# A change to a kernel

A Trainium2 kernel in raw Bass. Each change is traced through the code before it is run; then its result is given, and at the end why.

## The inputs

The reference program's inputs, by name, type and shape:

~~~text
x: float32 [8, 128, 128]
ctx_1024: float32 [8, 128, 128]
L0_attn_in_proj_w: float32 [512, 128]
L0_attn_conv_w: float32 [256, 1, 4]
L0_attn_conv_bias: float32 [256]
L0_attn_x_proj_w: float32 [40, 256]
L0_attn_dt_proj_w: float32 [256, 8]
L0_attn_dt_proj_bias: float32 [256]
L0_attn_A_log: float32 [256, 16]
L0_attn_D_skip: float32 [256]
L0_attn_convb_w: float32 [256, 1, 4]
L0_attn_convb_bias: float32 [256]
L0_attn_x_proj_b_w: float32 [40, 256]
L0_attn_dt_proj_b_w: float32 [256, 8]
L0_attn_dt_proj_b_bias: float32 [256]
L0_attn_A_b_log: float32 [256, 16]
L0_attn_D_b_skip: float32 [256]
L0_attn_out_proj_w: float32 [128, 256]
L0_xattn_Wq: float32 [128, 128]
L0_xattn_Wk: float32 [128, 128]
L0_xattn_Wv: float32 [128, 128]
L0_xattn_Wo: float32 [128, 128]
L0_ffn_gate_w: float32 [128, 8]
L0_ffn_w1: float32 [8, 128, 512]
L0_ffn_w2: float32 [8, 512, 128]
~~~

## The kernel

This version passes the check below. Parts that the changes do not touch are left out, as marked.

~~~python
from contextlib import ExitStack
import concourse.bass as bass
from concourse import mybir
F32 = mybir.dt.float32
BF16 = mybir.dt.bfloat16
U32 = mybir.dt.uint32
ALU = mybir.AluOpType
ACT = mybir.ActivationFunctionType
AX = mybir.AxisListType
P = 128
BANK = 512
EPS = 1e-5
def decoder_layer_kernel(nc, x, ctx_1024, in_proj_w, conv_w, conv_bias, x_proj_w, dt_proj_w, dt_proj_bias,
                         A_log, D_skip, convb_w, convb_bias, x_proj_b_w, dt_proj_b_w, dt_proj_b_bias,
                         A_b_log, D_b_skip, out_proj_w, Wq, Wk, Wv, Wo, gate_w, w1, w2, out):
    B, S, D = x.shape
    T = B * S
    TH = T // 2
    HB = B // 2
    DI = in_proj_w.shape[0] // 2
    NH = DI // P
    N = A_log.shape[1]
    R = dt_proj_w.shape[1]
    K = conv_w.shape[2]
    PAD = K - 1
    SP = S + 2 * PAD
    B3, C0, DT0 = 3 * N, 64, 96
    XM = DT0 + R
    VB = 6
    HEADS = 16
    DH = D // HEADS
    GH = 4
    CH = 8
    E = gate_w.shape[1]
    F = w1.shape[2]
    FC = F // P
    CAP = 160
    HC = CAP // 2
    SLOTS = E * CAP
    ST = SLOTS // P
    SCALE = float(DH) ** -0.5
    assert S == P and D == P and TH == BANK and NH == 2 and CH * S == 2 * BANK
    d_slots = nc.dram_tensor("dispatched_tokens", (SLOTS + T, D), F32).ap()
    d_expert = nc.dram_tensor("expert_outputs", (SLOTS + P, D), F32).ap()
    with ExitStack() as ctx:
        def sb(name, shape, dt=F32):
            return ctx.enter_context(nc.sbuf_tensor(name, shape, dt))
        def sem(name):
            return ctx.enter_context(nc.semaphore(name))
        bank = ctx.enter_context(nc.psum_tensor("bank", [P, 8, BANK], F32))
# ... lines 51 to 56 left out
        wqkvo = early[:, 512:1024].rearrange("p (n d) -> p n d", n=4)
        wout = early[:, 1024:1280]
        xproj = early[0:R + 2 * N, 1280:1792].rearrange("p (a d) -> p a d", a=2)
# ... lines 60 to 64 left out
        dtw = sb("dtw", [P, 2, NH, XM])
# ... lines 66 to 71 left out
        woutT = sb("woutT", [P, NH, D])
        xprojT = sb("xprojT", [P, 2, NH, XM])
        dtT = sb("dtT", [P, 2, NH, P])
        qkvoT = sb("qkvoT", [P, 4, D])
        diag_d = sb("diag_d", [P, 2, NH, P])
        sel = sb("sel", [B3, N, P], BF16)
        uT = sb("uT", [P, 2, NH, T])
# ... lines 79 to 86 left out
        delta = sb("delta", [P, 2, NH, T])
        du = uT
        arena = sb("arena", [P, 12, T])
        head_mask = sb("head_mask", [P, GH])
        k_maskT = sb("k_maskT", [P, B, GH, S])
        k_flat = k_maskT[:, :, :, :].rearrange("p b j k -> p (b j k)")
        v_ext = sb("v_ext", [P, B, HEADS, DH + 1])
        x1 = x_tok
        x2 = ctx_tok
        stats = sb("stats", [P, B, 6])
        moments = sb("moments", [P, B, 2])
        rstd = sb("rstd", [P, B])
        neg_half = sb("neg_half", [P, B])
        soft = [[(arena[:, 3 * h, :], arena[:, 3 * h + 1, :], arena[:, 3 * h + 2, :]) for h in range(NH)],
                [(k_flat[:, 2 * T * h:2 * T * h + T], k_flat[:, 2 * T * h + T:2 * T * h + 2 * T],
                  k_flat[:, 2 * T * h:2 * T * h + T]) for h in range(NH)]]
        rmax = sb("rmax", [P, 2, CH])
        rinv = sb("rinv", [P, HEADS])
        route = sb("route", [P, 3, B, E])
        route_b = sb("route_b", [P, 8, B])
        zeros = sb("zeros", [P, D])
# ... lines 108 to 117 left out
        ctxT = arena[:, 10, :]
        dA = [[arena[:, 2 * (g % 2) + h, :] for h in range(NH)] for g in range(2)]
        dBx = [[arena[:, 4 + 2 * (g % 2) + h, :] for h in range(NH)] for g in range(2)]
        hs = [[arena[:, 8 + 2 * (g % 2) + h, :] for h in range(NH)] for g in range(2)]
        rests = soft_t[0:2 * N, :]
        y_rest = arena[:, 0, 0:BANK]
        yzT = arena[:, 4:6, :]
        res1 = arena[:, 8, :].rearrange("p (b d) -> p b d", b=B)
        x1T = arena[:, 9, :]
        qT = arena[:, 10, :]
        prob = [arena[:, c, :].rearrange("p (h k) -> p h k", h=CH) for c in range(2)]
        probT = [arena[:, 2 + c, :].rearrange("p (h k) -> p h k", h=CH) for c in range(2)]
        attn = arena[:, 6, :].rearrange("p (b d) -> p b d", b=B)
        attnT = arena[:, 7, :].rearrange("p (b d) -> p b d", b=B)
        res2 = arena[:, 8, :].rearrange("p (b d) -> p b d", b=B)
        x2T = arena[:, 9, :]
        xe = arena[:, 0:2, :].rearrange("p a t -> p (a t)")[:, 0:SLOTS].rearrange("p (j d) -> p j d", j=ST)
# ... lines 135 to 142 left out
        def col(vec, h):
            return vec_cols[:, NH * vec + h:NH * vec + h + 1]
        x_in, win_in, small_in, wout_in = sem("x_in"), sem("win_in"), sem("small_in"), sem("wout_in")
        conv_w_in, small_gp_in = sem("conv_w_in"), sem("small_gp_in")
        ctx_in, attn_w_in, moe_w_in = sem("ctx_in"), sem("attn_w_in"), sem("moe_w_in")
# ... lines 148 to 150 left out
        ident_ok, consts_ok, dtw_ok, pads_ok = sem("ident_ok"), sem("consts_ok"), sem("dtw_ok"), sem("pads_ok")
# ... lines 152 to 157 left out
        dA_ok, dBx_ok, scanned = sem("dA_ok"), sem("dBx_ok"), sem("scanned")
        turned, acc_ok, part_ok, added = sem("turned"), sem("acc_ok"), sem("y_part_ok"), sem("added")
        var_ok, rstd_ok, x1_ok, x2_ok = sem("var_ok"), sem("rstd_ok"), sem("x1_ok"), sem("x2_ok")
        exp_ok = sem("exp_ok")
        gate_d, gate_exp, route_mask = sem("gate_shifted"), sem("gate_exp"), sem("route_mask")
        slots_ok, zero_ok, dispatched, xe_in = sem("slots_ok"), sem("zero_ok"), sem("dispatched"), sem("xe_in")
        eo_out, gathered, y_ok, stored = sem("eo_out"), sem("gathered"), sem("y_ok"), sem("stored")
        plan = [("xT0", 0), ("xT1", 1), ("winT", 2), ("wkT0", 3)]
        plan += [(f"xi{h}{th}", 2 * h + th) for h in range(NH) for th in range(2)]
        plan += [("u0_0", 4), ("u0_1", 5), ("xproj", 6), ("dtw", 7), ("wkT1", 0), ("woutT", 1), ("qkvo", 2)]
        plan += [("z00", 3), ("z01", 6), ("z10", 7), ("z11", 0), ("x0_0", 2), ("x0_1", 3), ("c0", 7)]
        plan += [(f"d0{h}{th}", 2 * h + th) for h in range(NH) for th in range(2)]
        plan += [("skip0_0", 7), ("skip0_1", 4), ("skip0_2", 5), ("y_rest", 6), ("u1_0", 0), ("u1_1", 1)]
# ... lines 171 to 175 left out
        plan += [("o0", 4), ("o1", 5), ("k0", 0), ("k1", 1), ("v0", 2), ("v1", 3)]
        plan += [("x1T0", 6), ("x1T1", 7), ("q0", 4), ("q1", 5)]
        plan += [("s0", 0, 2)]
        for i in range(1, 2 * B + 6):
            if i < 2 * B:
                plan += [(f"s{i}", 2 * (i % 2), 2)]
            if i <= 2 * B:
                plan += [(f"pT{i - 1}", 4, 2)]
            if i % 2 == 1 and 3 <= i < 2 * B + 3:
                plan += [(f"av{i // 2 - 1}", 6)]
            if i % 2 == 0 and 4 <= i < 2 * B + 4:
                plan += [(f"oT{i // 2 - 2}", 7)]
            if i % 2 == 1 and 5 <= i < 2 * B + 5:
                plan += [(f"wo{i // 2 - 2}", 7)]
        plan += [("x2T0", 4), ("x2T1", 5), ("logits", 6), ("count", 7), ("xeT0", 0), ("xeT1", 1), ("xeT2", 2)]
# ... lines 191 to 193 left out
        where, before, holder, uses = {}, {}, [None] * 8, [0] * 8
# ... lines 195 to 203 left out
        def wait_read(eng, name):
            i, n = where[name]
            eng.wait_ge(read[i], n + 1)
        def to_fill(pe, name):
            for old in before[name]:
                wait_read(pe, old)
            return bank[:, where[name][0], :]
        def filled(name, last):
            last.then_inc(full[where[name][0]], 1)
        def to_read(eng, name):
            i, n = where[name]
            eng.wait_ge(full[i], n + 1)
            return bank[:, i, :]
        def was_read(name, last):
            last.then_inc(read[where[name][0]], 1)
        SOFT_STEPS = ((9, 11), (10, 12), (13, 14), (14, 15))
        def half(th):
            return slice(TH * th, TH * th + TH)
        def group(g):
            return slice(HB * g, HB * g + HB)
        def tiles(ap, n):
            return ap.rearrange("p (a c) -> p a c", a=n)
# ... lines 226 to 263 left out
        def _(gp):
            steps = [0]
            def link(ins):
                steps[0] += 1
                ins.then_inc(pool, 1)
                gp.wait_ge(pool, steps[0])
# ... lines 270 to 278 left out
            gp.memset(xT[:, :, PAD + S:SP], 0.0).then_inc(pads_ok, 1)
            gp.memset(dtw[:, :, :, 0:DT0], 0.0).then_inc(dtw_ok, 1)
            gp.memset(xi[:, :, :, 0:PAD], 0.0).then_inc(pads_ok, 1)
            gp.memset(xi[:, :, :, PAD + S:SP], 0.0).then_inc(pads_ok, 1)
            gp.memset(xprojT[:, :, :, :], 0.0).then_inc(xpad_ok, 1)
            gp.memset(zeros[:, :], 0.0).then_inc(consts_ok, 1)
            gp.memset(v_ext[:, :, :, DH:DH + 1], 1.0).then_inc(consts_ok, 1)
            gp.memset(neg_half[:, :], -0.5).then_inc(consts_ok, 1)
            gp.memset(ones[:, :], 1.0).then_inc(consts_ok, 1)
            link(gp.memset(tri[:, :], 1.0))
            gp.affine_select(out=tri[:, :], in_=tri[:, :], compare_op=ALU.is_ge, fill=0.0, base=0,
                             pattern=[[1, P]], channel_multiplier=-1).then_inc(consts_ok, 1)
            gp.iota(rev_e[:, :, :], pattern=[[0, B], [-1, E]], base=E, channel_multiplier=0,
                    allow_small_or_imprecise_dtypes=True).then_inc(consts_ok, 1)
            gp.iota(dump[:, :], pattern=[[S, B]], base=SLOTS, channel_multiplier=1,
                    allow_small_or_imprecise_dtypes=True).then_inc(consts_ok, 1)
            def weigh_u(dr, h):
                gp.wait_ge(delta_ok, NH * dr + h + 1)
                for th in range(2):
                    wait_read(gp, f"u{dr}_{th}")
                gp.wait_ge(silu_ok, dr + 1)
                gp.wait_ge(u_used, dr + 1)
                gp.tensor_tensor(du[:, dr, h, :], delta[:, dr, h, :], uT[:, dr, h, :], ALU.mult).then_inc(du_ok, 1)
            def dbx_step(g, slot, dr, restarts=False):
                gp.wait_ge(b_sb, g + 1)
                for h in range(NH):
                    if not isinstance(g, int) or g >= 2:
                        gp.wait_ge(scanned, NH * (g - 2) + h + 1)
                    if restarts:
                        edge = (S - 1) * dr
                        link(gp.memset(tiles(dA[slot][h], B)[:, :, edge:edge + 1], 0.0))
                    gp.tensor_tensor(dBx[slot][h], du[:, dr, h, :], b_row[:, slot, :], ALU.mult).then_inc(dBx_ok, 1)
            for h in range(NH):
                weigh_u(0, h)
# ... lines 313 to 320 left out
            with gp.Fori(1, N // 2, 1) as i:
                for j in range(2):
                    dbx_step(N + 2 * i + j, j, 1)
            def rstds(norm):
                for g in range(2):
                    gp.wait_ge(var_ok, B * norm + HB * g + HB)
                    link(gp.tensor_scalar(rstd[:, group(g)], moments[:, group(g), 1], EPS, None, ALU.add))
                    gp.tensor_tensor(rstd[:, group(g)], rstd[:, group(g)], neg_half[:, group(g)],
                                     ALU.pow).then_inc(rstd_ok, 1)
            rstds(0)
            rstds(1)
            gp.wait_ge(zero_ok, 32)
            gp.wait_ge(slots_ok, 1)
            for b in range(B):
                gp.indirect_dma_start(d_slots, bass.IndirectOffsetOnAxis(slot_u[:, b:b + 1], 0),
                                      x2[:, b, :], None).then_inc(dispatched, 16)
            gp.wait_ge(slots_ok, 2)
            gp.wait_ge(eo_out, 16 * (E // 2))
# ... lines 339 to 343 left out
        def _(sc):
            def evacuate(name, dst, rearranged=lambda ap: ap, func=ACT.Copy, **how):
                was_read(name, sc.activation(dst, rearranged(to_read(sc, name)), func, **how))
            evacuate("xT1", xT[:, group(1), PAD:PAD + S], lambda ap: tiles(ap, HB))
# ... lines 348 to 354 left out
            def silu_u(dr):
                for th in range(2):
                    evacuate(f"u{dr}_{th}", uT[:, dr, 0, half(th)], func=ACT.Silu, bias=col(dr, 0))
                sc.wait_ge(conv_ok, dr + 1)
                sc.activation(uT[:, dr, 1, :], u_pre[:, dr, :], ACT.Silu, bias=col(dr, 1)).then_inc(silu_ok, 1)
            wait_read(sc, "xproj")
            silu_u(0)
            evacuate("qkvo", qkvoT[:, :, :], lambda ap: tiles(ap, 4))
            for h in range(NH):
                for th in range(2):
                    evacuate(f"z{h}{th}", szT[:, h, half(th)], func=ACT.Silu)
            def copy_rows(dr, th):
                sc.activation(rows[C0:XM, half(th)], to_read(sc, f"x{dr}_{th}")[C0:XM, :],
                              ACT.Copy).then_inc(dt_rows_ok, 1)
            def copy_c(dr):
                evacuate(f"c{dr}", c_col[:, dr, :, :], lambda ap: tiles(ap[:, 0:B * N], B))
            def abs_relu(dr, h, th):
                e, relu, _ = soft[dr][h]
                name = f"d{dr}{h}{th}"
                sc.activation(e[:, half(th)], to_read(sc, name), ACT.Abs, bias=col(2 + dr, h)).then_inc(act, 1)
                evacuate(name, relu[:, half(th)], func=ACT.Relu, bias=col(2 + dr, h))
            def exp_abs(dr, h):
                e = soft[dr][h][0]
                sc.wait_ge(act, 2 * NH * dr + 2 * h + 2)
                sc.activation(e, e, ACT.Exp, scale=-1.0).then_inc(soft_in, 1)
            def log_one_plus(dr, h):
                e, _, ln = soft[dr][h]
                sc.wait_ge(soft_in, 2 * NH * dr + NH)
                if dr:
                    sc.wait_ge(e_used, NH * dr + h + 1)
                sc.activation(ln, e, ACT.Ln, bias=1.0).then_inc(soft_in, 1)
# ... lines 386 to 398 left out
            def y_parts(g, n, slot, dr):
                sc.wait_ge(turned, 4 * g + 4)
                if not isinstance(g, int) or g >= 2:
                    sc.wait_ge(added, g - 1)
                for b in range(VB, B):
                    at = DI * (b - VB)
                    last = sc.activation(y_part[:, slot, at:at + DI], bank[:, 5, at:at + DI], ACT.Copy,
                                         scale=c_col[:, dr, b, bass.ds(n, 1)])
                last.then_inc(part_ok, 1)
            def scan_step(g, n, slot, dr):
                sc.wait_ge(b_bc, g + 1)
                if not isinstance(g, int) or g >= 2:
                    sc.wait_ge(dBx_ok, NH * (g - 1))
                sc.activation(b_row[:, slot, :], bank[:, 0:2, :].rearrange("p a t -> p (a t)"),
                              ACT.Copy).then_inc(b_sb, 1)
                inner = slice(1 - dr, S - dr)
                for h in range(NH):
                    if not isinstance(g, int) or g >= 2:
                        sc.wait_ge(scanned, NH * (g - 2) + h + 1)
                    sc.activation(tiles(dA[slot][h], B)[:, :, inner], tiles(delta[:, dr, h, :], B)[:, :, inner],
                                  ACT.Exp, scale=a_neg[:, dr, h, bass.ds(n, 1)]).then_inc(dA_ok, 1)
# ... lines 420 to 454 left out
                    last = sc.activation(k_maskT[:, group(g), j, :], src, ACT.Copy, scale=head_mask[:, j:j + 1])
                was_read(f"k{g}", last)
            for g in range(2):
                evacuate(f"v{g}", v_ext[:, group(g), :, 0:DH].rearrange("p b h e -> p (b h) e"),
                         lambda ap: tiles(ap, HB * HEADS))
            evacuate("x1T1", x1T[:, half(1)])
            for g in range(2):
                evacuate(f"q{g}", qT[:, half(g)])
            for i in range(2 * B + 1):
                if i < 2 * B:
                    wait_read(sc, f"s{i}")
                    sc.activation(prob[i % 2], prob[i % 2], ACT.Exp, scale=SCALE).then_inc(exp_ok, 1)
                if i >= 1:
                    c = i - 1
                    to_read(sc, f"pT{c}")
                    was_read(f"pT{c}", sc.activation(probT[c % 2].rearrange("p h k -> p (h k)"),
                                                     bank[:, 4:6, :].rearrange("p a t -> p (a t)"), ACT.Copy))
            evacuate("x2T1", x2T[:, half(1)])
            sc.wait_ge(gate_d, 1)
            sc.activation(route[:, 1, :, :], route[:, 0, :, :], ACT.Exp).then_inc(gate_exp, 1)
            evacuate("xeT0", xeT[:, 0:BANK])
            evacuate("xeT2", xeT[:, 2 * BANK:SLOTS], lambda ap: ap[:, 0:SLOTS - 2 * BANK])
# ... lines 477 to 484 left out
        def _(pe):
            def turn(dst, src):
                return pe.transpose(dst, src, ident[0:src.shape[0], 0:src.shape[0]])
            def turn_group(name, sources):
                dst = to_fill(pe, name)
                for n, src in enumerate(sources):
                    last = turn(dst[0:src.shape[1], src.shape[0] * n:src.shape[0] * (n + 1)], src)
                filled(name, last)
# ... lines 493 to 504 left out
            def project_in(name, c, th):
                dst = to_fill(pe, name)
                filled(name, pe.matmul(dst, winT[:, c, :], xT[:, group(th), PAD:PAD + S], start=True, stop=True))
# ... lines 508 to 510 left out
            def conv(dr):
                wait_read(pe, f"wkT{dr}")
                for th in range(2):
                    dst = to_fill(pe, f"u{dr}_{th}")
                    for k in range(K):
                        off = k if dr == 0 else 2 * PAD - k
                        last = pe.matmul(dst, wkT[:, dr, k, :], xT[:, group(th), off:off + S],
                                         start=(k == 0), stop=(k == K - 1))
                    filled(f"u{dr}_{th}", last)
# ... lines 520 to 522 left out
            RX = R + 2 * N
# ... lines 524 to 531 left out
            pe.wait_ge(wout_in, 16)
            turn_group("woutT", [wout[:, P * h:P * h + P] for h in range(NH)])
            pe.wait_ge(attn_w_in, 64)
            turn_group("qkvo", [wqkvo[:, n, :] for n in range(4)])
            for h in range(NH):
                for th in range(2):
                    project_in(f"z{h}{th}", NH + h, th)
            def project_rows(dr, th):
                wait_read(pe, f"u{dr}_{th}")
                pe.wait_ge(silu_ok, dr + 1)
                dst = to_fill(pe, f"x{dr}_{th}")
                for h in range(NH):
                    last = pe.matmul(dst[0:XM, :], xprojT[:, dr, h, :], uT[:, dr, h, half(th)],
                                     start=(h == 0), stop=(h == NH - 1))
                filled(f"x{dr}_{th}", last)
            def turn_c(dr):
                pe.wait_ge(dt_rows_ok, 2 * dr + 2)
                dst = to_fill(pe, f"c{dr}")
                for b in range(B):
                    last = pe.transpose(dst[:, N * b:N * b + N], rows[C0:C0 + N, S * b:S * b + S],
                                        ident[C0:C0 + N, C0:C0 + N])
                filled(f"c{dr}", last)
            def project_delta(dr, h, th):
                pe.wait_ge(dt_rows_ok, 2 * dr + th + 1)
                dst = to_fill(pe, f"d{dr}{h}{th}")
                filled(f"d{dr}{h}{th}", pe.matmul(dst, dtT[DT0:XM, dr, h, :], rows[DT0:XM, half(th)],
                                                  start=True, stop=True))
# ... lines 559 to 584 left out
            def to_all(dr, n, done):
                for th in range(2):
                    last = pe.matmul(bank[:, th, :], sel[:, bass.ds(n, 1), :].rearrange("p a m -> p (a m)"),
                                     parts[:, dr, half(th)], start=True, stop=True)
                last.then_inc(done, 1)
            def add_part(g, slot):
                pe.wait_ge(part_ok, g + 1)
                return pe.matmul(bank[:, 6, :], ident[:, :], y_part[:, slot, :], start=False, stop=False,
                                 skip_group_check=True)
# ... lines 594 to 653 left out
            for g in range(2):
                turn_group(f"ctxT{g}", [ctx_tok[:, b, :] for b in range(HB * g, HB * g + HB)])
            wait_read(pe, "woutT")
            for g in range(2):
                for h in range(NH):
# ... lines 659 to 666 left out
            for g in range(2):
                wait_read(pe, f"ctxT{g}")
                dst = to_fill(pe, f"k{g}")
                filled(f"k{g}", pe.matmul(dst, qkvoT[:, 1, :], ctxT[:, half(g)], start=True, stop=True))
            for g in range(2):
                dst = to_fill(pe, f"v{g}")
                for b in range(HB):
                    t0 = TH * g + S * b
                    last = pe.matmul(dst[:, D * b:D * b + D], ctxT[:, t0:t0 + S], qkvoT[:, 2, :],
                                     start=True, stop=True)
                filled(f"v{g}", last)
            for g in range(2):
                pe.wait_ge(x1_ok, HB * (g + 1))
                turn_group(f"x1T{g}", [x1[:, b, :] for b in range(HB * g, HB * g + HB)])
            for g in range(2):
                wait_read(pe, f"x1T{g}")
                dst = to_fill(pe, f"q{g}")
                filled(f"q{g}", pe.matmul(dst, qkvoT[:, 0, :], x1T[:, half(g)], start=True, stop=True))
            def scores(i):
                b, c = i // 2, i % 2
                to_fill(pe, f"s{i}")
                for g in (2 * c, 2 * c + 1):
                    rows = slice(32 * g, 32 * g + 32)
                    last = pe.matmul(bank[:, g, :], qT[rows, S * b:S * b + S],
                                     k_maskT[rows, b, :, :].rearrange("p j k -> p (j k)"), start=True, stop=True)
                filled(f"s{i}", last)
            def turn_probs(i):
                pe.wait_ge(exp_ok, i + 1)
                to_fill(pe, f"pT{i}")
                for h in range(CH):
                    last = turn(bank[:, 4 + h // 4, S * (h % 4):S * (h % 4) + S], prob[i % 2][:, h, :])
                filled(f"pT{i}", last)
            def weigh_values(i):
                b, c = i // 2, i % 2
                wait_read(pe, f"pT{i}")
                dst = to_fill(pe, f"av{b}")
                for h in range(CH * c, CH * c + CH):
                    last = pe.matmul(dst[:, (DH + 1) * h:(DH + 1) * (h + 1)], probT[c][:, h % CH, :],
                                     v_ext[:, b, h, :], start=True, stop=True)
                if c:
                    filled(f"av{b}", last)
            for g in range(2):
                wait_read(pe, f"q{g}")
                wait_read(pe, f"k{g}")
                wait_read(pe, f"v{g}")
            pe.wait_ge(consts_ok, 7)
            scores(0)
            for i in range(1, 2 * B + 6):
                if i < 2 * B:
                    scores(i)
                if i <= 2 * B:
                    turn_probs(i - 1)
                if 2 <= i <= 2 * B + 1:
                    weigh_values(i - 2)
                if i % 2 == 0 and 4 <= i < 2 * B + 4:
                    b = i // 2 - 2
                    wait_read(pe, f"av{b}")
                    turn_group(f"oT{b}", [attn[:, b, :]])
                if i % 2 == 1 and 5 <= i < 2 * B + 5:
                    b = i // 2 - 2
                    dst = to_fill(pe, f"wo{b}")
                    filled(f"wo{b}", pe.matmul(dst[:, 0:D], attnT[:, b, :], qkvoT[:, 3, :], start=True, stop=True))
            for g in range(2):
                pe.wait_ge(x2_ok, HB * (g + 1))
                turn_group(f"x2T{g}", [x2[:, b, :] for b in range(HB * g, HB * g + HB)])
            pe.wait_ge(moe_w_in, 48)
            dst = to_fill(pe, "logits")
            for b in range(B):
                wait_read(pe, f"x2T{b // HB}")
                last = pe.matmul(dst[:, E * b:E * b + E], x2T[:, S * b:S * b + S], gate[:, :], start=True, stop=True)
            filled("logits", last)
            pe.wait_ge(route_mask, 1)
            dst = to_fill(pe, "count")
            masks = route_mask_bf[:, :, :].rearrange("p b e -> p (b e)")
            pe.matmul(dst[:, 0:B * E], tri[:, :], masks, start=True, stop=False, skip_group_check=True)
# ... lines 742 to 768 left out
        def _(ve):
            steps = [0]
            def link(ins):
                steps[0] += 1
                ins.then_inc(dve, 1)
                ve.wait_ge(dve, steps[0])
            def evacuate(name, dst, rearranged=lambda ap: ap):
                was_read(name, ve.tensor_copy(dst, rearranged(to_read(ve, name))))
# ... lines 777 to 784 left out
            def conv(dr):
                pre = tiles(u_pre[:, dr, :], B)
                for k in range(K):
                    off = k if dr == 0 else 2 * PAD - k
                    src, tap = xi[:, 1, :, off:off + S], cw[:, dr, 1, k:k + 1]
                    if k == 0:
                        link(ve.tensor_scalar(pre, src, tap, None, ALU.mult))
                    else:
                        last = ve.scalar_tensor_tensor(pre, src, tap, pre, ALU.mult, ALU.add)
                        if k < K - 1:
                            link(last)
                last.then_inc(conv_ok, 1)
# ... lines 797 to 808 left out
            was_read("xproj", ve.tensor_copy(vec_cols[:, :], src[:, 256:256 + 6 * NH]))
            evacuate("wkT1", wkT[:, 1, :, :], lambda ap: tiles(ap, K))
            evacuate("woutT", woutT[:, :, :], lambda ap: tiles(ap[:, 0:NH * P], NH))
# ... lines 812 to 837 left out
            def log1p_rest(dr, h):
                e, relu, _ = soft[dr][h]
                ve.wait_ge(soft_in, 2 * NH * dr + h + 1)
                link(ve.tensor_scalar(soft_t[:, :], e, 1.0, -1.0, ALU.add, ALU.add))
                link(ve.tensor_tensor(soft_t[:, :], e, soft_t[:, :], ALU.subtract))
                ve.tensor_tensor(relu, relu, soft_t[:, :], ALU.add).then_inc(e_used, 1)
                ve.wait_ge(e_used, NH * dr + h + 1)
            def finish_delta(dr, h):
                _, relu, ln = soft[dr][h]
                ve.wait_ge(soft_in, 2 * NH * dr + NH + h + 1)
                ve.tensor_tensor(delta[:, dr, h, :], relu, ln, ALU.add).then_inc(delta_ok, 1)
# ... lines 849 to 858 left out
            def scan_step(g, slot, dr):
                for h in range(NH):
                    ve.wait_ge(dA_ok, NH * g + h + 1)
                    ve.wait_ge(dBx_ok, NH * g + h + 1)
                    if not isinstance(g, int) or g >= 2:
                        ve.wait_ge(turned, 4 * (g - 1))
                    o, a, v = hs[slot][h], dA[slot][h], dBx[slot][h]
                    if dr:
                        o, a, v = o[:, ::-1], a[:, ::-1], v[:, ::-1]
                    ve.tensor_tensor_scan(o, a, v, 0.0, ALU.mult, ALU.add).then_inc(scanned, 1)
            def sum_y(g, n, dr):
                for b in range(VB):
                    ve.wait_ge(turned, 4 * g + b // 2 + 1)
                    if isinstance(g, int) and g == 0:
                        wait_read(ve, f"skip0_{b // 2}")
                    else:
                        ve.wait_ge(acc_ok, VB * (g - 1) + b + 1)
                    at = DI * (b % 2)
                    ve.scalar_tensor_tensor(acc[:, b, :], bank[:, 2 + b // 2, at:at + DI],
                                            c_col[:, dr, b, bass.ds(n, 1)], acc[:, b, :],
                                            ALU.mult, ALU.add).then_inc(acc_ok, 1)
# ... lines 880 to 910 left out
            def moments_of(res, b):
                link(ve.bn_stats(stats[:, b, :], res[:, b, :]))
                ve.bn_aggr(moments[:, b, :], stats[:, b, :]).then_inc(var_ok, 1)
            def normalize(res, dst, norm, g, done):
                ve.wait_ge(rstd_ok, 2 * norm + g + 1)
                for b in range(HB * g, HB * g + HB):
                    ve.tensor_scalar(dst[:, b, :], res[:, b, :], moments[:, b, 0:1], rstd[:, b:b + 1],
                                     ALU.subtract, ALU.mult).then_inc(done, 1)
            for g in range(2):
                src = tiles(to_read(ve, f"o{g}"), HB)
# ... lines 921 to 927 left out
            def shift_scores(i):
                c = i % 2
                to_read(ve, f"s{i}")
                src = bank[:, 2 * c:2 * c + 2, :].rearrange("p a (j k) -> p (a j) k", j=GH)
                if i >= 2:
                    to_read(ve, f"pT{i - 2}")
                    wait_read(ve, f"s{i - 2}")
                link(ve.tensor_reduce(rmax[:, c, :], src, AX.X, ALU.max))
                was_read(f"s{i}", ve.tensor_tensor(prob[c], src, rmax[:, c, :].unsqueeze(2).to_broadcast([P, CH, S]),
                                                   ALU.subtract))
            def normalize_heads(b):
                o = to_read(ve, f"av{b}")[:, 0:HEADS * (DH + 1)].rearrange("p (h e) -> p h e", h=HEADS)
                link(ve.reciprocal(rinv[:, :].unsqueeze(2), o[:, :, DH:DH + 1]))
                was_read(f"av{b}", ve.tensor_tensor(
                    attn[:, b, :].rearrange("p (h e) -> p h e", h=HEADS), o[:, :, 0:DH],
                    rinv[:, :].unsqueeze(2).to_broadcast([P, HEADS, DH]), ALU.mult))
            for i in range(2 * B + 6):
                if i < 2 * B:
                    shift_scores(i)
                if i % 2 == 1 and 3 <= i < 2 * B + 3:
                    normalize_heads(i // 2 - 1)
                if i % 2 == 0 and 4 <= i < 2 * B + 4:
                    b = i // 2 - 2
                    evacuate(f"oT{b}", attnT[:, b, :], lambda ap: ap[:, 0:P])
                if i % 2 == 1 and 5 <= i < 2 * B + 5:
                    b = i // 2 - 2
                    src = to_read(ve, f"wo{b}")
                    was_read(f"wo{b}", ve.tensor_tensor(res2[:, b, :], src[:, 0:D], x1[:, b, :], ALU.add))
                    wait_read(ve, f"wo{b}")
                    moments_of(res2, b)
                if i == 2 * HB + 5:
                    normalize(res2, x2, 1, 0, x2_ok)
            normalize(res2, x2, 1, 1, x2_ok)
            evacuate("x2T0", x2T[:, half(0)])
            top, chosen, total, prob_top, place, fits, slot, take = (route_b[:, k, :] for k in range(8))
            def over_e(ap):
                return ap.unsqueeze(2).to_broadcast([P, B, E])
            logits = to_read(ve, "logits")[:, 0:B * E].rearrange("p (b e) -> p b e", b=B)
# ... lines 966 to 1000 left out
_INS = ["x", "ctx_1024", "L0_attn_in_proj_w", "L0_attn_conv_w", "L0_attn_conv_bias", "L0_attn_x_proj_w",
# ... lines 1002 to 1005 left out
def kernel(**inputs):
# ... lines 1007 to 1012 left out
    for name in _INS:
        a = _np.ascontiguousarray(inputs[name])
        arrays[f"in_{name}"] = a
        args.append(nc.dram_tensor(f"in_{name}", a.shape, _mybir.dt.from_np(a.dtype), kind="ExternalInput").ap())
    shape = inputs["x"].shape
    args.append(nc.dram_tensor("out_0", shape, _mybir.dt.from_np(_np.dtype("float32")), kind="ExternalOutput").ap())
# ... lines 1019 to 1022 left out
~~~

## The check

Each version is built for the chip and then run in the instruction-level simulator with its race detector on. The run must end, and the outputs must be finite and agree with the reference within bounds. A version can fail by a data race, a semaphore race, a deadlock, NaN or inf, wrong values, a read of memory that it has not written, or a refusal by the build. The simulator fills memory that was never written with NaN and refuses most reads of bytes that still belong to an earlier tile.

## Change 1, to the kernel above

~~~diff
--- before.py
+++ after.py
@@ -31,6 +31,7 @@
     DH = D // HEADS
     GH = 4
     CH = 8
+    LAST = 2 * B + 6
     E = gate_w.shape[1]
     F = w1.shape[2]
     FC = F // P
@@ -72,7 +73,8 @@
         woutT = sb("woutT", [P, NH, D])
         xprojT = sb("xprojT", [P, 2, NH, XM])
         dtT = sb("dtT", [P, 2, NH, P])
-        qkvoT = sb("qkvoT", [P, 4, D])
+        qkvT = sb("qkvT", [P, 3, D])
+        woT = sb("woT", [P, HEADS // GH, D])
         diag_d = sb("diag_d", [P, 2, NH, P])
         sel = sb("sel", [B3, N, P], BF16)
         uT = sb("uT", [P, 2, NH, T])
@@ -90,7 +92,7 @@
         head_mask = sb("head_mask", [P, GH])
         k_maskT = sb("k_maskT", [P, B, GH, S])
         k_flat = k_maskT[:, :, :, :].rearrange("p b j k -> p (b j k)")
-        v_ext = sb("v_ext", [P, B, HEADS, DH + 1])
+        v_pad = delta[:, :, :, :].rearrange("p a h t -> p (a h t)").rearrange("p (b h e) -> p b h e", b=B, h=HEADS)
         x1 = x_tok
         x2 = ctx_tok
         stats = sb("stats", [P, B, 6])
@@ -101,7 +103,7 @@
                 [(k_flat[:, 2 * T * h:2 * T * h + T], k_flat[:, 2 * T * h + T:2 * T * h + 2 * T],
                   k_flat[:, 2 * T * h:2 * T * h + T]) for h in range(NH)]]
         rmax = sb("rmax", [P, 2, CH])
-        rinv = sb("rinv", [P, HEADS])
+        rsum = sb("rsum", [P, 2, CH])
         route = sb("route", [P, 3, B, E])
         route_b = sb("route_b", [P, 8, B])
         zeros = sb("zeros", [P, D])
@@ -119,16 +121,16 @@
         dA = [[arena[:, 2 * (g % 2) + h, :] for h in range(NH)] for g in range(2)]
         dBx = [[arena[:, 4 + 2 * (g % 2) + h, :] for h in range(NH)] for g in range(2)]
         hs = [[arena[:, 8 + 2 * (g % 2) + h, :] for h in range(NH)] for g in range(2)]
+        wo_pad = arena[:, 11, 0:BANK].rearrange("p (h e) -> p h e", h=HEADS)
         rests = soft_t[0:2 * N, :]
         y_rest = arena[:, 0, 0:BANK]
-        yzT = arena[:, 4:6, :]
+        yzT = uT[:, 0, :, :]
         res1 = arena[:, 8, :].rearrange("p (b d) -> p b d", b=B)
         x1T = arena[:, 9, :]
         qT = arena[:, 10, :]
-        prob = [arena[:, c, :].rearrange("p (h k) -> p h k", h=CH) for c in range(2)]
-        probT = [arena[:, 2 + c, :].rearrange("p (h k) -> p h k", h=CH) for c in range(2)]
-        attn = arena[:, 6, :].rearrange("p (b d) -> p b d", b=B)
-        attnT = arena[:, 7, :].rearrange("p (b d) -> p b d", b=B)
+        prob = [arena[:, c, :].rearrange("p (h k) -> p h k", h=CH) for c in range(3)]
+        probT = [arena[:, 3 + c, :].rearrange("p (h k) -> p h k", h=CH) for c in range(2)]
+        outT = [arena[:, 6, BANK * c:BANK * c + BANK] for c in range(2)]
         res2 = arena[:, 8, :].rearrange("p (b d) -> p b d", b=B)
         x2T = arena[:, 9, :]
         xe = arena[:, 0:2, :].rearrange("p a t -> p (a t)")[:, 0:SLOTS].rearrange("p (j d) -> p j d", j=ST)
@@ -158,13 +160,15 @@
         dA_ok, dBx_ok, scanned = sem("dA_ok"), sem("dBx_ok"), sem("scanned")
         turned, acc_ok, part_ok, added = sem("turned"), sem("acc_ok"), sem("y_part_ok"), sem("added")
         var_ok, rstd_ok, x1_ok, x2_ok = sem("var_ok"), sem("rstd_ok"), sem("x1_ok"), sem("x2_ok")
-        exp_ok = sem("exp_ok")
+        exp_ok, sums_ok, prob_ok = sem("exp_ok"), sem("sums_ok"), sem("prob_ok")
+        av_done = sem("av_done")
+        wo_pad_ok, v_zero = sem("wo_pad_ok"), sem("v_zero")
         gate_d, gate_exp, route_mask = sem("gate_shifted"), sem("gate_exp"), sem("route_mask")
         slots_ok, zero_ok, dispatched, xe_in = sem("slots_ok"), sem("zero_ok"), sem("dispatched"), sem("xe_in")
         eo_out, gathered, y_ok, stored = sem("eo_out"), sem("gathered"), sem("y_ok"), sem("stored")
         plan = [("xT0", 0), ("xT1", 1), ("winT", 2), ("wkT0", 3)]
         plan += [(f"xi{h}{th}", 2 * h + th) for h in range(NH) for th in range(2)]
-        plan += [("u0_0", 4), ("u0_1", 5), ("xproj", 6), ("dtw", 7), ("wkT1", 0), ("woutT", 1), ("qkvo", 2)]
+        plan += [("u0_0", 4), ("u0_1", 5), ("xproj", 6), ("dtw", 7), ("wkT1", 0), ("woutT", 1), ("qkv", 2), ("woT", 4)]
         plan += [("z00", 3), ("z01", 6), ("z10", 7), ("z11", 0), ("x0_0", 2), ("x0_1", 3), ("c0", 7)]
         plan += [(f"d0{h}{th}", 2 * h + th) for h in range(NH) for th in range(2)]
         plan += [("skip0_0", 7), ("skip0_1", 4), ("skip0_2", 5), ("y_rest", 6), ("u1_0", 0), ("u1_1", 1)]
@@ -176,15 +180,13 @@
         plan += [("o0", 4), ("o1", 5), ("k0", 0), ("k1", 1), ("v0", 2), ("v1", 3)]
         plan += [("x1T0", 6), ("x1T1", 7), ("q0", 4), ("q1", 5)]
         plan += [("s0", 0, 2)]
-        for i in range(1, 2 * B + 6):
-            if i < 2 * B:
-                plan += [(f"s{i}", 2 * (i % 2), 2)]
-            if i <= 2 * B:
-                plan += [(f"pT{i - 1}", 4, 2)]
-            if i % 2 == 1 and 3 <= i < 2 * B + 3:
-                plan += [(f"av{i // 2 - 1}", 6)]
+        for i in range(LAST):
+            if i + 1 < 2 * B:
+                plan += [(f"s{i + 1}", 2 * ((i + 1) % 2), 2)]
+            if 2 <= i < 2 * B + 2:
+                plan += [(f"pT{i - 2}", 4, 2)]
             if i % 2 == 0 and 4 <= i < 2 * B + 4:
-                plan += [(f"oT{i // 2 - 2}", 7)]
+                plan += [(f"av{i // 2 - 2}", 6)]
             if i % 2 == 1 and 5 <= i < 2 * B + 5:
                 plan += [(f"wo{i // 2 - 2}", 7)]
         plan += [("x2T0", 4), ("x2T1", 5), ("logits", 6), ("count", 7), ("xeT0", 0), ("xeT1", 1), ("xeT2", 2)]
@@ -281,8 +283,10 @@
             gp.memset(xi[:, :, :, 0:PAD], 0.0).then_inc(pads_ok, 1)
             gp.memset(xi[:, :, :, PAD + S:SP], 0.0).then_inc(pads_ok, 1)
             gp.memset(xprojT[:, :, :, :], 0.0).then_inc(xpad_ok, 1)
+            link(gp.memset(wo_pad, 0.0))
+            gp.wait_ge(attn_w_in, 64)
+            gp.tensor_copy(wo_pad[:, :, 0:DH], wqkvo[:, 3, :].rearrange("p (h e) -> p h e", h=HEADS)).then_inc(wo_pad_ok, 1)
             gp.memset(zeros[:, :], 0.0).then_inc(consts_ok, 1)
-            gp.memset(v_ext[:, :, :, DH:DH + 1], 1.0).then_inc(consts_ok, 1)
             gp.memset(neg_half[:, :], -0.5).then_inc(consts_ok, 1)
             gp.memset(ones[:, :], 1.0).then_inc(consts_ok, 1)
             link(gp.memset(tri[:, :], 1.0))
@@ -321,14 +325,24 @@
             with gp.Fori(1, N // 2, 1) as i:
                 for j in range(2):
                     dbx_step(N + 2 * i + j, j, 1)
+            def rstd_of(norm, g):
+                gp.wait_ge(var_ok, B * norm + HB * g + HB)
+                link(gp.tensor_scalar(rstd[:, group(g)], moments[:, group(g), 1], EPS, None, ALU.add))
+                gp.tensor_tensor(rstd[:, group(g)], rstd[:, group(g)], neg_half[:, group(g)],
+                                 ALU.pow).then_inc(rstd_ok, 1)
             def rstds(norm):
                 for g in range(2):
-                    gp.wait_ge(var_ok, B * norm + HB * g + HB)
-                    link(gp.tensor_scalar(rstd[:, group(g)], moments[:, group(g), 1], EPS, None, ALU.add))
-                    gp.tensor_tensor(rstd[:, group(g)], rstd[:, group(g)], neg_half[:, group(g)],
-                                     ALU.pow).then_inc(rstd_ok, 1)
+                    rstd_of(norm, g)
+            gp.wait_ge(dA_ok, NH * 2 * N)
+            gp.memset(v_pad[:, :, :, DH:32], 0.0).then_inc(v_zero, 1)
             rstds(0)
-            rstds(1)
+            for i in range(2 * B):
+                if i == 2 * HB + 6:
+                    rstd_of(1, 0)
+                gp.wait_ge(sums_ok, i + 1)
+                gp.tensor_tensor(prob[i % 3], prob[i % 3], rsum[:, i % 2, :].unsqueeze(2).to_broadcast([P, CH, S]),
+                                 ALU.mult).then_inc(prob_ok, 1)
+            rstd_of(1, 1)
             gp.wait_ge(zero_ok, 32)
             gp.wait_ge(slots_ok, 1)
             for b in range(B):
@@ -359,7 +373,8 @@
                 sc.activation(uT[:, dr, 1, :], u_pre[:, dr, :], ACT.Silu, bias=col(dr, 1)).then_inc(silu_ok, 1)
             wait_read(sc, "xproj")
             silu_u(0)
-            evacuate("qkvo", qkvoT[:, :, :], lambda ap: tiles(ap, 4))
+            evacuate("qkv", qkvT[:, :, :], lambda ap: tiles(ap[:, 0:3 * D], 3))
+            evacuate("woT", woT[:, :, :], lambda ap: tiles(ap, HEADS // GH))
             for h in range(NH):
                 for th in range(2):
                     evacuate(f"z{h}{th}", szT[:, h, half(th)], func=ACT.Silu)
@@ -455,20 +470,27 @@
                     last = sc.activation(k_maskT[:, group(g), j, :], src, ACT.Copy, scale=head_mask[:, j:j + 1])
                 was_read(f"k{g}", last)
             for g in range(2):
-                evacuate(f"v{g}", v_ext[:, group(g), :, 0:DH].rearrange("p b h e -> p (b h) e"),
+                evacuate(f"v{g}", v_pad[:, group(g), :, 0:DH].rearrange("p b h e -> p (b h) e"),
                          lambda ap: tiles(ap, HB * HEADS))
             evacuate("x1T1", x1T[:, half(1)])
             for g in range(2):
                 evacuate(f"q{g}", qT[:, half(g)])
-            for i in range(2 * B + 1):
+            for i in range(LAST):
                 if i < 2 * B:
                     wait_read(sc, f"s{i}")
-                    sc.activation(prob[i % 2], prob[i % 2], ACT.Exp, scale=SCALE).then_inc(exp_ok, 1)
-                if i >= 1:
-                    c = i - 1
+                    sc.activation(prob[i % 3], prob[i % 3], ACT.Exp, scale=SCALE).then_inc(exp_ok, 1)
+                if 2 <= i < 2 * B + 2:
+                    c = i - 2
                     to_read(sc, f"pT{c}")
+                    if c >= 2:
+                        sc.wait_ge(av_done, c - 1)
                     was_read(f"pT{c}", sc.activation(probT[c % 2].rearrange("p h k -> p (h k)"),
                                                      bank[:, 4:6, :].rearrange("p a t -> p (a t)"), ACT.Copy))
+                if i % 2 == 0 and 4 <= i < 2 * B + 4:
+                    b = i // 2 - 2
+                    if b >= 2:
+                        to_read(sc, f"wo{b - 2}")
+                    evacuate(f"av{b}", outT[b % 2])
             evacuate("x2T1", x2T[:, half(1)])
             sc.wait_ge(gate_d, 1)
             sc.activation(route[:, 1, :, :], route[:, 0, :, :], ACT.Exp).then_inc(gate_exp, 1)
@@ -532,7 +554,9 @@
             pe.wait_ge(wout_in, 16)
             turn_group("woutT", [wout[:, P * h:P * h + P] for h in range(NH)])
             pe.wait_ge(attn_w_in, 64)
-            turn_group("qkvo", [wqkvo[:, n, :] for n in range(4)])
+            turn_group("qkv", [wqkvo[:, n, :] for n in range(3)])
+            pe.wait_ge(wo_pad_ok, 1)
+            turn_group("woT", [wo_pad[:, GH * g:GH * g + GH, :].rearrange("p h e -> p (h e)") for g in range(HEADS // GH)])
             for h in range(NH):
                 for th in range(2):
                     project_in(f"z{h}{th}", NH + h, th)
@@ -667,12 +691,12 @@
             for g in range(2):
                 wait_read(pe, f"ctxT{g}")
                 dst = to_fill(pe, f"k{g}")
-                filled(f"k{g}", pe.matmul(dst, qkvoT[:, 1, :], ctxT[:, half(g)], start=True, stop=True))
+                filled(f"k{g}", pe.matmul(dst, qkvT[:, 1, :], ctxT[:, half(g)], start=True, stop=True))
             for g in range(2):
                 dst = to_fill(pe, f"v{g}")
                 for b in range(HB):
                     t0 = TH * g + S * b
-                    last = pe.matmul(dst[:, D * b:D * b + D], ctxT[:, t0:t0 + S], qkvoT[:, 2, :],
+                    last = pe.matmul(dst[:, D * b:D * b + D], ctxT[:, t0:t0 + S], qkvT[:, 2, :],
                                      start=True, stop=True)
                 filled(f"v{g}", last)
             for g in range(2):
@@ -681,7 +705,7 @@
             for g in range(2):
                 wait_read(pe, f"x1T{g}")
                 dst = to_fill(pe, f"q{g}")
-                filled(f"q{g}", pe.matmul(dst, qkvoT[:, 0, :], x1T[:, half(g)], start=True, stop=True))
+                filled(f"q{g}", pe.matmul(dst, qkvT[:, 0, :], x1T[:, half(g)], start=True, stop=True))
             def scores(i):
                 b, c = i // 2, i % 2
                 to_fill(pe, f"s{i}")
@@ -691,41 +715,44 @@
                                      k_maskT[rows, b, :, :].rearrange("p j k -> p (j k)"), start=True, stop=True)
                 filled(f"s{i}", last)
             def turn_probs(i):
-                pe.wait_ge(exp_ok, i + 1)
+                pe.wait_ge(prob_ok, i + 1)
                 to_fill(pe, f"pT{i}")
                 for h in range(CH):
-                    last = turn(bank[:, 4 + h // 4, S * (h % 4):S * (h % 4) + S], prob[i % 2][:, h, :])
+                    last = turn(bank[:, 4 + h // 4, S * (h % 4):S * (h % 4) + S], prob[i % 3][:, h, :])
                 filled(f"pT{i}", last)
             def weigh_values(i):
                 b, c = i // 2, i % 2
                 wait_read(pe, f"pT{i}")
-                dst = to_fill(pe, f"av{b}")
+                dst = bank[:, where[f"av{b}"][0], :] if c else to_fill(pe, f"av{b}")
                 for h in range(CH * c, CH * c + CH):
-                    last = pe.matmul(dst[:, (DH + 1) * h:(DH + 1) * (h + 1)], probT[c][:, h % CH, :],
-                                     v_ext[:, b, h, :], start=True, stop=True)
+                    g, j = h // GH, h % GH
+                    last = pe.matmul(dst[32 * j:32 * j + 32, S * g:S * g + S], v_pad[:, b, h, :],
+                                     probT[c][:, h % CH, :], start=True, stop=True)
+                    if h == CH - 1:
+                        last.then_inc(av_done, 1)
                 if c:
                     filled(f"av{b}", last)
             for g in range(2):
                 wait_read(pe, f"q{g}")
                 wait_read(pe, f"k{g}")
                 wait_read(pe, f"v{g}")
-            pe.wait_ge(consts_ok, 7)
+            pe.wait_ge(v_zero, 1)
             scores(0)
-            for i in range(1, 2 * B + 6):
-                if i < 2 * B:
-                    scores(i)
-                if i <= 2 * B:
-                    turn_probs(i - 1)
-                if 2 <= i <= 2 * B + 1:
-                    weigh_values(i - 2)
-                if i % 2 == 0 and 4 <= i < 2 * B + 4:
+            for i in range(LAST):
+                if i + 1 < 2 * B:
+                    scores(i + 1)
+                if 2 <= i < 2 * B + 2:
+                    turn_probs(i - 2)
+                if 3 <= i < 2 * B + 3:
+                    weigh_values(i - 3)
+                if i % 2 == 1 and 5 <= i < 2 * B + 5:
                     b = i // 2 - 2
                     wait_read(pe, f"av{b}")
-                    turn_group(f"oT{b}", [attn[:, b, :]])
-                if i % 2 == 1 and 5 <= i < 2 * B + 5:
-                    b = i // 2 - 2
                     dst = to_fill(pe, f"wo{b}")
-                    filled(f"wo{b}", pe.matmul(dst[:, 0:D], attnT[:, b, :], qkvoT[:, 3, :], start=True, stop=True))
+                    for g in range(HEADS // GH):
+                        last = pe.matmul(dst[:, 0:D], outT[b % 2][:, S * g:S * g + S], woT[:, g, :],
+                                         start=(g == 0), stop=(g == HEADS // GH - 1))
+                    filled(f"wo{b}", last)
             for g in range(2):
                 pe.wait_ge(x2_ok, HB * (g + 1))
                 turn_group(f"x2T{g}", [x2[:, b, :] for b in range(HB * g, HB * g + HB)])
@@ -735,6 +762,7 @@
                 wait_read(pe, f"x2T{b // HB}")
                 last = pe.matmul(dst[:, E * b:E * b + E], x2T[:, S * b:S * b + S], gate[:, :], start=True, stop=True)
             filled("logits", last)
+            pe.wait_ge(consts_ok, 6)
             pe.wait_ge(route_mask, 1)
             dst = to_fill(pe, "count")
             masks = route_mask_bf[:, :, :].rearrange("p b e -> p (b e)")
@@ -929,33 +957,31 @@
                 c = i % 2
                 to_read(ve, f"s{i}")
                 src = bank[:, 2 * c:2 * c + 2, :].rearrange("p a (j k) -> p (a j) k", j=GH)
+                if i >= 3:
+                    to_read(ve, f"pT{i - 3}")
                 if i >= 2:
-                    to_read(ve, f"pT{i - 2}")
                     wait_read(ve, f"s{i - 2}")
                 link(ve.tensor_reduce(rmax[:, c, :], src, AX.X, ALU.max))
-                was_read(f"s{i}", ve.tensor_tensor(prob[c], src, rmax[:, c, :].unsqueeze(2).to_broadcast([P, CH, S]),
+                was_read(f"s{i}", ve.tensor_tensor(prob[i % 3], src, rmax[:, c, :].unsqueeze(2).to_broadcast([P, CH, S]),
                                                    ALU.subtract))
-            def normalize_heads(b):
-                o = to_read(ve, f"av{b}")[:, 0:HEADS * (DH + 1)].rearrange("p (h e) -> p h e", h=HEADS)
-                link(ve.reciprocal(rinv[:, :].unsqueeze(2), o[:, :, DH:DH + 1]))
-                was_read(f"av{b}", ve.tensor_tensor(
-                    attn[:, b, :].rearrange("p (h e) -> p h e", h=HEADS), o[:, :, 0:DH],
-                    rinv[:, :].unsqueeze(2).to_broadcast([P, HEADS, DH]), ALU.mult))
-            for i in range(2 * B + 6):
+            def sum_exps(i):
+                ve.wait_ge(exp_ok, i + 1)
+                if i >= 2:
+                    ve.wait_ge(prob_ok, i - 1)
+                link(ve.tensor_reduce(rsum[:, i % 2, :], prob[i % 3], AX.X, ALU.add))
+                ve.reciprocal(rsum[:, i % 2, :], rsum[:, i % 2, :]).then_inc(sums_ok, 1)
+            for i in range(LAST + 1):
                 if i < 2 * B:
                     shift_scores(i)
-                if i % 2 == 1 and 3 <= i < 2 * B + 3:
-                    normalize_heads(i // 2 - 1)
-                if i % 2 == 0 and 4 <= i < 2 * B + 4:
-                    b = i // 2 - 2
-                    evacuate(f"oT{b}", attnT[:, b, :], lambda ap: ap[:, 0:P])
-                if i % 2 == 1 and 5 <= i < 2 * B + 5:
-                    b = i // 2 - 2
+                if 1 <= i <= 2 * B:
+                    sum_exps(i - 1)
+                if i % 2 == 0 and 6 <= i < 2 * B + 6:
+                    b = i // 2 - 3
                     src = to_read(ve, f"wo{b}")
                     was_read(f"wo{b}", ve.tensor_tensor(res2[:, b, :], src[:, 0:D], x1[:, b, :], ALU.add))
                     wait_read(ve, f"wo{b}")
                     moments_of(res2, b)
-                if i == 2 * HB + 5:
+                if i == 2 * HB + 6:
                     normalize(res2, x2, 1, 0, x2_ok)
             normalize(res2, x2, 1, 1, x2_ok)
             evacuate("x2T0", x2T[:, half(0)])
~~~

### Trace

1. The hunks in order.
   - `LAST = 2 * B + 6`. From `TH == BANK`, T = 1024 and B = 8, HB = 4, so LAST = 22.
   - `qkvoT` becomes `qkvT` [P,3,D] and `woT` [P,4,D].
   - `v_ext` becomes `v_pad`, a view on `delta`; `rinv` becomes `rsum`.
   - `wo_pad` is placed on arena 11 and `yzT` on `uT[:, 0]`. `prob` takes arena 0-2, `probT` 3-4, `outT` 6.
   - New semaphores: `sums_ok`, `prob_ok`, `av_done`, `wo_pad_ok`, `v_zero`.
   - The plan gains `woT` on bank 4, re-times s, pT and av, and drops oT.
   - Pool: fills `wo_pad`, loses one `consts_ok` increment, zeroes `v_pad`, and multiplies prob by the reciprocal sums.
   - Scalar: evacuates qkv, woT and av, and waits on `av_done`.
   - PE: turns `wo_pad`, runs `weigh_values` with transposed outputs, and accumulates four matmuls per wo.
   - Vector: `sum_exps` replaces `normalize_heads`, with a new residual schedule.

2. Space and shapes. `qkvT` plus `woT` take 7·128·4 = 3584 bytes against 2048, while `v_ext` frees 8·16·9·4 = 4608, so SBUF use shrinks. `delta` holds 2·2·1024 = 4096 floats, and 4096/(8·16) gives e = 32, matching `DH:32` in the memset. `wo_pad` is 512 = 16·32. Both views fit exactly.

3. `wo_pad` and `woT`. Is the padding written before it is read? `link(gp.memset(wo_pad, 0.0))` waits for completion, the copy waits `attn_w_in` 64, and PE waits `wo_pad_ok` 1 before `turn_group("woT", ...)`. Four 128×128 turns fill bank 4's 512 columns; `to_fill` waits for the Scalar reads of `u0_0`. Arena 11 is next `hs[1][1]`; its scan waits on `dA_ok`, raised by Scalar after it evacuated woT. Arena views in the omitted lines cannot be examined.

4. `v_pad` over `delta`. Can the memset overtake a reader? `gp.wait_ge(dA_ok, NH * 2 * N)` covers every Exp that reads delta over 2N steps. Pool's own readers in `weigh_u` come before the `dBx` work that the scans needed. Scalar's v evacuation writes columns 0:8 and Pool writes 8:32, which are disjoint, and PE waits for v reads and `v_zero` before scores. This closes. `yzT` on `uT[:, 0]` comes after the direction-0 `dBx` products, which the scans waited for.

5. `consts_ok`. Six increments remain: zeros, neg_half, ones, tri, rev_e, dump. PE's wait is now 6, before `tri` is used. Could rev_e be unordered for Vector at the logits, since that wait follows `filled("logits", last)`? Pool raised `v_zero` after all those fills, and PE waited for it. Each Pool core takes its share of instructions in order, so `v_zero` implies the earlier fills finished. Any other `consts_ok` waits are in omitted lines and cannot be judged.

6. Numerators. For Vector at i = 3, `prob[0]` is overwritten after `to_read(ve, "pT0")`, so PE has finished turning chunk 0. Pool's product is earlier than that, because PE waits `prob_ok`. `rsum[:, i % 2]` is reused only after `prob_ok` ≥ i − 1, which is product i−2. At i = 15 that is 14, and 14 increments have been issued by product 13. The reduce-to-reciprocal hazard has a `link`. Pool's operands are SBUF, so they are legal for it.

7. `weigh_values` arithmetic. v_pad[:, b, h, :] is K = 128, M = 32, and probT is 128×128. The output is 32 partitions at 32j and 128 columns at S·g. The Trainium skill allows column-tile starts of 0, 32, 64 and 96, and says different column tiles may use one PSUM bank together. Each is a single start-and-stop matmul, so clearing bits in that quadrant harms no open sum. The padded rows are zero, and the four wo matmuls contract (j, e) against `woT`. The arithmetic is sound.

8. `av_done`, its increments. The lines are `for h in range(CH * c, CH * c + CH):` and `if h == CH - 1: last.then_inc(av_done, 1)`, with CH = 8.
   - Even chunk, c = 0: h runs 0..7, and h = 7 matches once.
   - Odd chunk, c = 1: h runs 8..15, and 7 never occurs; only `filled(f"av{b}", last)` fires, on `full[6]`.
   So `av_done` rises only in weigh 0, 2, 4, ..., 14, eight increments in all.

9. `av_done`, its waits. Scalar has `if c >= 2: sc.wait_ge(av_done, c - 1)` before copying pT c into `probT[c % 2]`. Does c − 1 suit a count of even chunks only?
   - c = 2 (Scalar i = 4): needs 1. Weigh 0 runs at PE i = 3, after pT0 was read. Met.
   - c = 3 (Scalar i = 5): needs 2. PE at i = 5 runs `turn_probs(3)`, then `weigh_values(2)`, which waits for pT2's read, already done. The count becomes 2. Met.
   - c = 4 (Scalar i = 6): needs 3. Weighs 0 and 2 gave 2; weigh 3 gives none. The third increment is in weigh 4, at PE i = 7.
   - Last, c = 15: needs 14, while the total ever issued is 8.

10. Could PE still reach weigh 4 while Scalar waits? `weigh_values(4)` begins with `wait_read(pe, "pT4")`, and the pT4 read increment is attached to the very Scalar activation behind `av_done` ≥ 3. Before that, `turn_probs(5)` at PE i = 7 has `to_fill` on banks 4 and 5, which also waits for pT4's read. Scalar cannot issue pT4's copy, PE cannot pass it, and no other printed line increments `av_done`. The two queues wait on each other for ever.

11. Is that point reached? Scalar's earlier work at i = 4 is exp 4, pT2 and `evacuate("av0", outT[0])`. av0 is filled by weigh 1 at PE i = 4, which needs pT1's read from Scalar i = 3. At i = 5 Scalar does exp 5 and pT3. At i = 6 it does exp 6 after `wait_read(sc, "s6")`. For that, Vector's `shift_scores(6)` needs `to_read(ve, "pT3")` and s6's fill at PE i = 5, both available. Vector at i = 6 also waits for wo0, issued at PE i = 5 after av0's read. So Scalar arrives at pT4 and stops.

12. Remaining places. Each av is evacuated after its odd half, and from b = 2 Scalar waits for wo b−2 before reusing `outT`. Vector's residuals use i = 6, 8, ..., 20 for b = 0..7. At i = 14 it waits for `rstd_of(1, 0)`, which Pool reaches after `sums_ok` 14, raised by `sum_exps(13)` earlier in the same trip. No second cycle appears there.

13. Weighing. Before chunk 4, the probT reuse at c = 2 and c = 3 is properly ordered and no printed access is unordered. The `av_done` count is short on every schedule, and the first wait it cannot meet is at chunk 4. The run should stop there with PE and Scalar blocked, before any output exists to compare. Forecast: a deadlock.

Verdict before the run: it deadlocks (chance of passing: 3 in 100).

### Result

The version deadlocked.

~~~text
DeadlockException: Deadlock detected!
simulate(): machine quiescent with 36 timeline(s) still parked — deadlock:
  core 0 I-1987: parked on SemWait { wait: SyncWait { sync_type: semaphore, id: 121, ant_name: Some("bank4_read"), wait_mode: sem_ge_imm, wait_value: Some(10), wait_reg: None }, receive_overhead_ns: 29 }
  core 0 I-316: parked on SemWait { wait: SyncWait { sync_type: semaphore, id: 162, ant_name: Some("sums_ok"), wait_mode: sem_ge_imm, wait_value: Some(8), wait_reg: None }, receive_overhead_ns: 35 }
[cut]
~~~

## Trying a fix

Steps 8 to 10 found it. I-1987's `bank4_read` 10 is likely pT4's read, awaited by `turn_probs(5)`; I-316's `sums_ok` 8 waits behind pT5. The message is cut. Counting even chunks suffices: weigh c-2 gives increment c/2, and odd reuse follows `evacuate(f"av{b}", ...)`.

~~~diff
--- before.py
+++ after.py
@@ -483,6 +483,6 @@
                     c = i - 2
                     to_read(sc, f"pT{c}")
-                    if c >= 2:
-                        sc.wait_ge(av_done, c - 1)
+                    if c >= 2 and c % 2 == 0:
+                        sc.wait_ge(av_done, c // 2)
                     was_read(f"pT{c}", sc.activation(probT[c % 2].rearrange("p h k -> p (h k)"),
                                                      bank[:, 4:6, :].rearrange("p a t -> p (a t)"), ACT.Copy))
~~~

Even c from 2 to 14 now needs counts 1 to 7 of the eight issued, each before PE needs pT c. Odd c follows the av evacuation of the previous Scalar trip, whose fill marks the end of the odd weigh. No instruction gains an increment. The printed tail shows no other cycle; the remaining risk is a hidden race on the reused arena or delta views, or wrong values from the padded weights. Chance of passing: 85 in 100.

The patched version passed the check.

The run confirms that the even-chunk counts are met and that the reused views and padded weights pass the check; it was not run on a chip. The patch cures the deadlock and gives up no overlap: PE issues `weigh_values(c - 2)` one trip before `turn_probs(c)`, so `to_read(sc, f"pT{c}")` already covers both parities. Removing the `av_done` wait is another place to mend, which no run tested. The `bank4_read` reading rests on left-out plan lines.

## Why change 1 failed

The rule, from the code, is that a `wait_ge` can be met only by increments that are issued before the waiter itself blocks the issuer. Before the change, the fill of pT c, issued on PE behind weigh c − 2, protected `probT[c % 2]` with no semaphore of its own.

A chip would hang too: its engines synchronise only through semaphores, as the Trainium skill says. That was not run.

The trace in hindsight. The forecast before the change ran was right, and by the true cause. Steps 8 to 10 decided it, and they hold; PE meets `turn_probs(5)` before `weigh_values(4)` in trip 7. Steps 3 and 5 named left-out lines; step 4's `yzT` claim also leaned on some. The patched version keeps those layouts, so its pass settles them for the simulator only.

To carry over. When a new semaphore guards the reuse of a double buffer, count its increments over both parities of the producer's loop and compare them with the consumer's threshold at the first few trips and the last. An increment tied to one fixed loop index may fire in only half the calls. Check also whether an existing wait already gives the order.
